# A change to a kernel

A Trainium2 kernel in raw Bass. Each change is traced through the code before it is run; then its result is given, and at the end why.

## The inputs

From the reference program:

~~~python
kernel_name = 'mk_vit_tower_d2_tok_img1024_r4_8de3d7'
~~~

The reference program's inputs, by name, type and shape:

~~~text
x: float32 [128, 3, 128, 128]
L0_tok_pixel_masks: float32 [4, 1, 168, 168]
L0_tok_conv_w: float32 [256, 3, 14, 14]
L0_tok_class_emb: float32 [256]
L0_tok_la_ln_q_g: float32 [256]
L0_tok_la_ln_q_b: float32 [256]
L0_tok_la_wq: float32 [256, 256]
L0_tok_la_ln_kv_g: float32 [256]
L0_tok_la_ln_kv_b: float32 [256]
L0_tok_la_wkv: float32 [256, 512]
L0_tok_la_proj_w: float32 [256, 256]
L0_tok_la_proj_b: float32 [256]
L0_tok_ga_ln_q_g: float32 [256]
L0_tok_ga_ln_q_b: float32 [256]
L0_tok_ga_wq: float32 [256, 256]
L0_tok_ga_ln_kv_g: float32 [256]
L0_tok_ga_ln_kv_b: float32 [256]
L0_tok_ga_wkv: float32 [256, 512]
L0_tok_ga_proj_w: float32 [256, 256]
L0_tok_ga_proj_b: float32 [256]
L0_tok_mod_w: float32 [256, 256]
L0_tok_mod_b: float32 [256]
L0_attn_Wq: float32 [256, 256]
L0_attn_bq: float32 [256]
L0_attn_Wk: float32 [256, 256]
L0_attn_bk: float32 [256]
L0_attn_Wv: float32 [256, 256]
L0_attn_bv: float32 [256]
L0_attn_Wo: float32 [256, 256]
L0_ffn_router_w: float32 [256, 8]
L0_ffn_w1: float32 [8, 256, 1024]
L0_ffn_b1: float32 [8, 1024]
L0_ffn_w2: float32 [8, 1024, 256]
L0_ffn_b2: float32 [8, 256]
L0_ffn_gamma: float32 [8, 256]
L0_ffn_beta: float32 [8, 256]
L1_attn_Wqkv: float32 [768, 256]
L1_attn_Wout: float32 [256, 256]
L1_ffn_base_W: float32 [256, 256]
L1_ffn_base_b: float32 [256]
L1_ffn_shared_A: float32 [16, 256]
L1_ffn_shared_B: float32 [256, 16]
L1_ffn_routed_A: float32 [6, 16, 256]
L1_ffn_routed_B: float32 [6, 256, 16]
L1_ffn_router_W: float32 [6, 256]
L1_ffn_router_b: float32 [6]
~~~

## The kernel

This version passes the check below. Parts that the changes do not touch are left out, as marked.

~~~python
from contextlib import ExitStack
import concourse.bass as bass
from concourse import mybir
ALU = mybir.AluOpType
ACT = mybir.ActivationFunctionType
AX = mybir.AxisListType.X
F32 = mybir.dt.float32
F32R = mybir.dt.float32r
U32 = mybir.dt.uint32
P = 128
C = 256
CH = C // P
NW = 9
NP = 9
KC = 5
KREST = 588 - 4 * P
GRP = 3
H8, DH8 = 8, 32
H16, D16 = 16, 16
T = NW + 1
QKV = 3 * C
E, FF = 8, 1024
FC = FF // P
BT = 2
NB = T // BT
BW = BT * P
PIECES = 8
E6, R16 = 6, 16
LOW = (E6 + 1) * R16
ZW = LOW + E6
NEG4 = -4.0e9
VECS = ["la_ln_q_g", "la_ln_q_b", "la_ln_kv_g", "la_ln_kv_b", "ga_ln_q_g", "ga_ln_q_b", "ga_ln_kv_g", "ga_ln_kv_b"]
LAQ, LAKV, GAQ, GAKV = 0, 4, 8, 12
ROWS = ["la_proj_b", "mod_b", "ga_proj_b", "class_emb"]
def earlier(k, cycle, slots=2):
    return slots if k >= slots else k + cycle - (k + ((cycle - 1 - k) // slots) * slots)
def vision_tower(nc, d, out):
    ctx = ExitStack()
    with ctx:
        def sb(name, shape, dt=F32, scope=None):
            return (scope or ctx).enter_context(nc.sbuf_tensor(name, shape, dt))
        sems = {}
        def sem(name):
            if name not in sems:
                sems[name] = ctx.enter_context(nc.semaphore(name))
            return sems[name]
        pair = [ctx.enter_context(nc.psum_tensor(f"banks{2 * i}", [P, 2, 512], F32)) for i in range(4)]
        def bank(i, a=0, b=C):
            return pair[i // 2][:, i % 2, a:b]
        h = sb("h", [P, T * C])
        ident = sb("ident", [P, P])
        iota = sb("iota", [P, 8])
        stats = [sb(f"stats{i}", [P, T, 6]) for i in range(2)]
        mv = [sb(f"mv{i}", [P, T, 2]) for i in range(2)]
        veps = [sb(f"veps{i}", [P, T]) for i in range(2)]
        mhalf = sb("mhalf", [P, 10])
# ... lines 57 to 59 left out
        def h_at(t, n=1):
            return h[:, t * C:(t + n) * C]
# ... lines 62 to 105 left out
        att = ExitStack()
        a_w = [sb(f"a_w{i}", [P, CH, QKV], F32, att) for i in range(2)]
        a_wo = [sb(f"a_wo{i}", [P, CH, C], F32, att) for i in range(2)]
        a_bias = sb("a_bias", [P, QKV], F32, att)
        a_xn = sb("a_xn", [P, 2, C], F32, att)
        a_xT = sb("a_xT", [P, 2, C], F32, att)
        a_qkv = sb("a_qkv", [P, T, QKV], F32, att)
        a_prod = sb("a_prod", [P, 2, T * C], F32, att)
        a_s = sb("a_s", [P, T * T * H16], F32, att)
        a_p = sb("a_p", [P, T * T * H16], F32, att)
        a_max = sb("a_max", [P, T * H16], F32, att)
        a_den = sb("a_den", [P, T * H16], F32, att)
        a_rden = sb("a_rden", [P, T * H16], F32, att)
        a_o = sb("a_o", [P, T * C], F32, att)
# ... lines 120 to 185 left out
        def phase(eng, n):
            eng.drain().then_inc(sem("phase_ended"), 1)
            eng.wait_ge(sem("phase_ended"), 5 * n)
        def mm3(pe, dst, a, b, start, stop):
            pe.matmul(dst, a[0], b[0], start=start, stop=False)
            pe.matmul(dst, a[0], b[1], start=False, stop=False)
            return pe.matmul(dst, a[1], b[0], start=False, stop=stop)
        def mm_rows(pe, dst, aT, w, a, b):
            for c in range(CH):
                last = pe.matmul(dst, aT[:, c * P:(c + 1) * P], w[:, c, a:b], start=(c == 0), stop=(c == CH - 1))
            return last
        def turn(pe, dst, src):
            for c in range(CH):
                last = pe.transpose(dst[:, c * P:(c + 1) * P], src[:, c * P:(c + 1) * P], ident[:, :])
            return last
        class Chain:
            def __init__(self, eng, name):
                self.eng, self.sem, self.n = eng, sem(name), 0
# ... lines 204 to 207 left out
        LN = ["class", "attention 0", "experts", "attention 1", "low rank"]
        def ln_place(which):
            return NW + LN.index(which), 1 - LN.index(which) % 2
        def inverse_std(pool, n, i=0):
            pool.wait_ge(sem("var_made"), n + 1)
            pool.tensor_tensor(rstd[i][:, :], veps[i][:, :], mhalf[:, :], ALU.pow).then_inc(sem("rstd_made"), 1)
        def shift_of(dve, n, i=0):
            dve.wait_ge(sem("rstd_made"), n + 1)
            dve.scalar_tensor_tensor(out=nmr[i][:, :], in0=mv[i][:, :, 0], scalar=-1.0, in1=rstd[i][:, :],
                                     op0=ALU.mult, op1=ALU.mult).then_inc(sem("nmr_made"), 1)
        def tile_stats(dve, which, t, src):
            n, i = ln_place(which)
            dve.bn_stats(stats[i][:, t, :], src).then_inc(sem(f"stats_made{i}"), 1)
            dve.wait_ge(sem(f"stats_made{i}"), T * stats_before(which) + t + 1)
            dve.tensor_copy(spare[:, 0:1], spare[:, 1:2]).then_inc(sem("spacer"), 1)
            dve.bn_aggr(mv[i][:, t, :], stats[i][:, t, :]).then_inc(sem(f"aggr_made{i}"), 1)
        def stats_before(which):
            return (0, NW, 1, NW + 1, 2)[LN.index(which)]
        def end_stats(dve, which):
            n, i = ln_place(which)
            dve.wait_ge(sem(f"aggr_made{i}"), T * (stats_before(which) + 1))
            dve.tensor_scalar(veps[i][:, :], mv[i][:, :, 1], 1e-5, None, ALU.add).then_inc(sem("var_made"), 1)
            shift_of(dve, n, i)
        def normalized_scales(act, which):
            act.wait_ge(sem("nmr_made"), NW + LN.index(which) + 1)
        def normalize(act, dst, src, t, i=0):
            return act.activation(dst, src, ACT.Identity, scale=rstd[i][:, t:t + 1], bias=nmr[i][:, t:t + 1])
        def affine(act, dst, src, v, name):
            for c in range(CH):
                act.activation(dst[:, c * P:(c + 1) * P], src[:, c * P:(c + 1) * P], ACT.Identity,
                               scale=vecs[:, v + c:v + c + 1], bias=vecs[:, v + 2 + c:v + 3 + c]).then_inc(sem(name), 1)
        def load_x(sp, n, g):
            if n > 0:
                sp.wait_ge(sem("x_lo_made"), NP * (n - 1) + GRP * g + GRP)
# ... lines 242 to 251 left out
               .then_inc(sem("x_hi_made"), 1)
        def split_x_lo(pool, n, k):
            pool.wait_ge(sem("x_hi_made"), NP * n + k + 1)
            pool.tensor_tensor(x_lo[:, k, :], xraw[:, k].rearrange("p c b -> p (c b)"), x_hi[:, k, :],
                               ALU.subtract).then_inc(sem("x_lo_made"), 1)
        def conv(pe, n, k):
            if n > 0 or k >= 2:
                pe.wait_ge(sem("pe_copied"), NP * n + k + 1 - earlier(k, NP))
            pe.wait_ge(sem("x_lo_made"), NP * n + k + 1)
            for c in range(KC):
                a = [x[:, k, c * P:(c + 1) * P] for x in (x_hi, x_lo)]
                last = mm3(pe, bank(k % 2), a, (wc_hi[:, c, :], wc_lo[:, c, :]), c == 0, c == KC - 1)
            last.then_inc(sem("conv_done"), 1)
# ... lines 265 to 267 left out
                act.wait_ge(sem("summed"), (NP - 1) * n)
# ... lines 269 to 276 left out
                dve.wait_ge(sem("summed"), (NP - 1) * n + k - 1)
            if k:
                dve.tensor_tensor(red_sum[:, :], pe_sb[:, 0:C] if k == 1 else red_sum[:, :],
                                  pe_sb[:, k * C:(k + 1) * C], ALU.add).then_inc(sem("summed"), 1)
# ... lines 281 to 284 left out
            dve.wait_ge(sem("summed"), (NP - 1) * (n + 1))
# ... lines 286 to 309 left out
        def split_xT_lo(dve, n, k):
            dve.wait_ge(sem("xg_hi_made"), NP * n + k + 1)
            dve.tensor_tensor(xg_lo[:, k % 2, :], bank(2 + k % 2), xg_hi[:, k % 2, :], ALU.subtract)\
               .then_inc(sem("xg_lo_made"), 1)
# ... lines 314 to 332 left out
        def turn_red(pe, n):
            pe.wait_ge(sem("redn_made"), n + 1)
            turn(pe, bank(6), redn).then_inc(sem("redT_done"), 1)
# ... lines 336 to 340 left out
        def project_q(pe, n):
            pe.wait_ge(sem("redT_made"), CH * (n + 1))
            mm_rows(pe, bank(7), redT, w_q, 0, C).then_inc(sem("q_done"), 1)
# ... lines 344 to 348 left out
        def by_head(x):
            return x[:, 0:NP * H8].rearrange("p (k h) -> p h k", k=NP)
        def by_key(x, slots=NP):
            return x[:, 0:slots * H8].rearrange("p (k h) -> p k h", k=slots)
        def over_keys(x):
            return x.unsqueeze(1).broadcast_to([P, NP, H8])
        def slots_of(n):
            return NP + 1 if n < NW else NP
# ... lines 357 to 376 left out
            dve.wait_ge(sem("exp_made"), n + 1)
# ... lines 378 to 396 left out
        def exponent(act, n):
            act.wait_ge(sem("score_made"), n + 1)
            act.activation(pr[:, :], sc[:, 0:NP * H8], ACT.Exp).then_inc(sem("exp_made"), 1)
# ... lines 400 to 440 left out
        EARLY = 5
# ... lines 442 to 539 left out
            def norm(s):
                normalize(act, xn[:, (s - 1) * C:s * C], local[:, (s - 1) * C:s * C], s - 1, 1).then_inc(sem("ga_xn_made"), 1)
# ... lines 542 to 562 left out
        def copy_gkv(act, s):
            act.wait_ge(sem("kv_done"), NP * NW + s)
            act.activation(kv_sb[:, s - 1, :], bank(4 + s % 2, 0, 2 * C), ACT.Copy).then_inc(sem("kv_copied"), 1)
        def local_stats(dve, n):
            dve.wait_ge(sem("local_made"), n + 1)
            tile_stats(dve, "class", n, local[:, n * C:(n + 1) * C])
# ... lines 569 to 591 left out
            dve.tensor_tensor(h_at(s - 1), bank(6 + s % 2), rows[:, C:2 * C], ALU.add).then_inc(sem("patch_made"), 1)
            dve.wait_ge(sem("patch_made"), s)
            tile_stats(dve, "attention 0", s - 1, h_at(s - 1))
        ENDS = {"w_loaded": 48, "qkv_made": 2 * T, "pool_prod_made": 12, "pool_prod_used": 12,
                "s_made": 1, "exp_made": 1, "p_made": 1}
        def seen(layer, name, count):
            return count + layer * ENDS.get(name, T)
        def keys(layer, t):
            return T if layer == 0 else t + 1
        def on_pool(layer, t):
            return t % 2 == 1 or t == 4
        def of_query(x, t, layer, ns):
            return x[:, t * T * H16:(t * T + ns) * H16]
        def score_products(eng, layer, t, dst):
            ns = keys(layer, t)
            return eng.tensor_tensor(dst[:, 0:ns * C].rearrange("p (s c) -> p s c", s=ns), a_qkv[:, 0:ns, C:2 * C],
                                     a_qkv[:, t, 0:C].unsqueeze(1).broadcast_to([P, ns, C]), ALU.mult)
        def value_products(eng, layer, t, dst):
            ns = keys(layer, t)
            return eng.tensor_tensor(dst[:, 0:ns * C].rearrange("p (s h d) -> p s h d", s=ns, d=D16),
                                     a_qkv[:, 0:ns, 2 * C:3 * C].rearrange("p s (h d) -> p s h d", d=D16),
                                     of_query(a_p, t, layer, ns).rearrange("p (s h) -> p s h", s=ns).unsqueeze(3)
                                     .broadcast_to([P, ns, H16, D16]), ALU.mult)
        def pool_attention(pool, layer):
            inverse_std(pool, *ln_place(f"attention {layer}"))
            n = 0
            for make, ready in ((score_products, False), (value_products, True)):
                if ready:
                    pool.wait_ge(sem("a_p_made"), seen(layer, "p_made", 1))
                for t in range(T):
                    if on_pool(layer, t):
                        if not ready:
                            pool.wait_ge(sem("a_qkv_made"), seen(layer, "qkv_made", 2 * keys(layer, t)))
                        if n:
                            pool.wait_ge(sem("a_pool_prod_used"), seen(layer, "pool_prod_used", n))
                        make(pool, layer, t, a_prod[:, 1, :]).then_inc(sem("a_pool_prod_made"), 1)
                        n += 1
        def pe_attention(pe, layer):
            w, wo = a_w[layer], a_wo[layer]
            pe.wait_ge(sem("a_w_loaded"), seen(layer, "w_loaded", 48 if layer == 0 else 32))
            def turn_x(t):
                pe.wait_ge(sem("a_xn_made"), seen(layer, "xn_made", t + 1))
                if t >= 2:
                    pe.wait_ge(sem("a_xT_made"), seen(layer, "xT_made", t - 1))
                turn(pe, bank(t % 2), a_xn[:, t % 2, :]).then_inc(sem("a_turned"), 1)
            def turn_o(t):
                pe.wait_ge(sem("a_o_made"), seen(layer, "o_made", t + 1))
                if t >= 2:
                    pe.wait_ge(sem("a_oT_made"), seen(layer, "oT_made", t - 1))
                turn(pe, bank(t % 2), a_o[:, t * C:(t + 1) * C]).then_inc(sem("a_o_turned"), 1)
            turn_x(0)
            for t in range(T):
                if t + 1 < T:
                    turn_x(t + 1)
                pe.wait_ge(sem("a_xT_made"), seen(layer, "xT_made", t + 1))
                if t >= 2:
                    pe.wait_ge(sem("a_qkv_made"), seen(layer, "qkv_made", 2 * (t - 1)))
                mm_rows(pe, bank(2 + t % 2, 0, 2 * C), a_xT[:, t % 2, :], w, 0, 2 * C)
                mm_rows(pe, bank(4 + t % 2), a_xT[:, t % 2, :], w, 2 * C, 3 * C).then_inc(sem("a_qkv_done"), 1)
            for t in range(T):
                turn_o(t)
                pe.wait_ge(sem("a_oT_made"), seen(layer, "oT_made", t + 1))
                if t >= 2:
                    pe.wait_ge(sem("a_h_made"), seen(layer, "h_made", t - 1))
                mm_rows(pe, bank(6 + t % 2), a_oT[:, t % 2, :], wo, 0, C).then_inc(sem("a_o_done"), 1)
        def act_attention(act, layer):
            normalized_scales(act, f"attention {layer}")
            def norm(t):
                if t >= 2:
                    act.wait_ge(sem("a_turned"), seen(layer, "turned", t - 1))
                normalize(act, a_xn[:, t % 2, :], h_at(t), t).then_inc(sem("a_xn_made"), 1)
            norm(0)
            norm(1)
            for t in range(T):
                act.wait_ge(sem("a_turned"), seen(layer, "turned", t + 1))
                if t >= 2:
                    act.wait_ge(sem("a_qkv_done"), seen(layer, "qkv_done", t - 1))
                act.activation(a_xT[:, t % 2, :], bank(t % 2), ACT.Copy).then_inc(sem("a_xT_made"), 1)
                if t + 2 < T:
                    norm(t + 2)
                if layer == 1 and t:
                    copy_qkv(act, t - 1)
            if layer == 1:
                copy_qkv(act, T - 1)
            act.wait_ge(sem("a_s_made"), seen(layer, "s_made", 1))
            act.activation(a_p[:, :], a_s[:, :], ACT.Exp, scale=D16 ** -0.5).then_inc(sem("a_exp_made"), 1)
            for t in range(T):
                act.wait_ge(sem("a_o_turned"), seen(layer, "o_turned", t + 1))
                if t >= 2:
                    act.wait_ge(sem("a_o_done"), seen(layer, "o_done", t - 1))
                act.activation(a_oT[:, t % 2, :], bank(t % 2), ACT.Copy).then_inc(sem("a_oT_made"), 1)
        def copy_qkv(act, t):
            act.wait_ge(sem("a_qkv_done"), seen(1, "qkv_done", t + 1))
            act.activation(a_qkv[:, t, 0:2 * C], bank(2 + t % 2, 0, 2 * C), ACT.Copy).then_inc(sem("a_qkv_made"), 1)
            act.activation(a_qkv[:, t, 2 * C:3 * C], bank(4 + t % 2), ACT.Copy).then_inc(sem("a_qkv_made"), 1)
        def dve_attention(dve, layer):
            link = Chain(dve, f"a{layer}_link")
            end_stats(dve, f"attention {layer}")
            if layer == 0:
                dve.wait_ge(sem("a_w_loaded"), seen(layer, "w_loaded", 48))
                for t in range(T):
                    dve.wait_ge(sem("a_qkv_done"), seen(layer, "qkv_done", t + 1))
                    dve.tensor_tensor(a_qkv[:, t, 0:2 * C], bank(2 + t % 2, 0, 2 * C), a_bias[:, 0:2 * C], ALU.add)\
                       .then_inc(sem("a_qkv_made"), 1)
                    dve.tensor_tensor(a_qkv[:, t, 2 * C:3 * C], bank(4 + t % 2), a_bias[:, 2 * C:3 * C], ALU.add)\
                       .then_inc(sem("a_qkv_made"), 1)
            else:
                link(dve.memset(a_s[:, :], NEG4))
            pooled = 0
            for t in range(T):
                dve.wait_ge(sem("a_qkv_made"), seen(layer, "qkv_made", 2 * keys(layer, t)))
                ns = keys(layer, t)
                slot = a_prod[:, int(on_pool(layer, t)), 0:ns * C]
                if on_pool(layer, t):
                    pooled += 1
                    dve.wait_ge(sem("a_pool_prod_made"), seen(layer, "pool_prod_made", pooled))
                else:
                    link(score_products(dve, layer, t, a_prod[:, 0, :]))
                st = of_query(a_s, t, layer, ns)
                ins = dve.tensor_reduce(st, slot.rearrange("p (x d) -> p x d", d=D16), AX, ALU.add)
                if on_pool(layer, t):
                    ins.then_inc(sem("a_pool_prod_used"), 1)
                    dve.wait_ge(sem("a_pool_prod_used"), seen(layer, "pool_prod_used", pooled))
                else:
                    link(ins)
                if layer == 1:
                    link(dve.tensor_scalar(st, st, -40.0, 40.0, ALU.max, ALU.min))
            s4 = a_s[:, :].rearrange("p (t s h) -> p t s h", t=T, s=T)
            p4 = a_p[:, :].rearrange("p (t s h) -> p t s h", t=T, s=T)
            if layer == 0:
                link(dve.memset(s4[:, 0, T - 1, :], NEG4))
                link(dve.memset(s4[:, T - 1, 0, :], NEG4))
            th = lambda x: x[:, :].rearrange("p (t h) -> p t h", t=T)
            over_s = lambda x: th(x).unsqueeze(2).broadcast_to([P, T, T, H16])
            link(dve.tensor_reduce(th(a_max), s4.rearrange("p t s h -> p t h s"), AX, ALU.max))
            dve.tensor_tensor(s4, s4, over_s(a_max), ALU.subtract).then_inc(sem("a_s_made"), 1)
            dve.wait_ge(sem("a_exp_made"), seen(layer, "exp_made", 1))
            link(dve.tensor_reduce(th(a_den), p4.rearrange("p t s h -> p t h s"), AX, ALU.add))
            link(dve.reciprocal(a_rden[:, :], a_den[:, :]))
            dve.tensor_tensor(p4, p4, over_s(a_rden), ALU.mult).then_inc(sem("a_p_made"), 1)
            dve.wait_ge(sem("a_p_made"), seen(layer, "p_made", 1))
            for t in range(T):
                ns = keys(layer, t)
                slot = a_prod[:, int(on_pool(layer, t)), 0:ns * C]
                if on_pool(layer, t):
                    pooled += 1
                    dve.wait_ge(sem("a_pool_prod_made"), seen(layer, "pool_prod_made", pooled))
                else:
                    link(value_products(dve, layer, t, a_prod[:, 0, :]))
                dve.tensor_reduce(a_o[:, t * C:(t + 1) * C], slot.rearrange("p (s c) -> p c s", s=ns), AX, ALU.add)\
                   .then_inc(sem("a_o_made"), 1)
                dve.wait_ge(sem("a_o_made"), seen(layer, "o_made", t + 1))
                if on_pool(layer, t):
                    dve.sem_inc(sem("a_pool_prod_used"), 1)
                if t >= 2:
                    add_o(dve, layer, t - 2)
            add_o(dve, layer, T - 2)
            add_o(dve, layer, T - 1)
        def add_o(dve, layer, t):
            dve.wait_ge(sem("a_o_done"), seen(layer, "o_done", t + 1))
            dve.tensor_tensor(h_at(t), bank(6 + t % 2), h_at(t), ALU.add).then_inc(sem("a_h_made"), 1)
            dve.wait_ge(sem("a_h_made"), seen(layer, "h_made", t + 1))
            tile_stats(dve, "experts" if layer == 0 else "low rank", t, h_at(t))
        def top_two(dve, link, x, t8, ti, tf, count):
# ... lines 756 to 761 left out
            link(dve.tensor_copy(tf[:, :, :], ti[:, :, 0:2]))
        def spread(dve, link, tf, w, hots, dst, n):
            for j in range(2):
                link(dve.tensor_tensor(hots[:, j], iota[:, 0:n].unsqueeze(1).broadcast_to([P, T, n]),
# ... lines 766 to 768 left out
        STEPS = 2 * NB * FC
        LAG = 2
        START = {"gelu_made": 2, "hid_made": 2, "down_made": FC, "res_made": 2, "gm_made": 2}
        def made(name, count):
            return count + START.get(name, 0)
        def where(j):
            par, r = divmod(j, NB * FC)
            b, fc = divmod(r, FC)
            return par, b, fc, par * NB + b
# ... lines 778 to 837 left out
        def load_expert(sp, e):
            rows_of = slice(e * P, (e + 1) * P)
            sp.dma_start(w1raw[e % 2][:, :], d["w1"][rows_of, :]).then_inc(sem(f"w_loaded{e % 2}"), 16)
            sp.dma_start(w2raw[e % 2][:, :], d["w2"][rows_of, :]).then_inc(sem(f"w_loaded{e % 2}"), 16)
# ... lines 842 to 847 left out
        def piece(j):
            r = j % (NB * FC)
            return r // 4 if r % 4 == 2 and r // 4 < PIECES else None
# ... lines 851 to 869 left out
            def norm(t):
                normalize(act, x2[:, t * C:(t + 1) * C], h_at(t), t, 1).then_inc(sem("x2_made"), 1)
# ... lines 872 to 882 left out
            def copy_gT(t):
                act.wait_ge(sem("g_turned"), t + 1)
                act.activation(gT[:, t, :], bank(6, 0, P)[0:E, :], ACT.Copy).then_inc(sem("gT_made"), 1)
# ... lines 886 to 916 left out
            def block_scale(ep, blk):
                pool.wait_ge(sem("bvar_made"), 2 * NB * ep + blk + 1)
                pool.tensor_tensor(brs[:, :], bve[:, :], mhalf[:, 0:BT], ALU.pow).then_inc(sem("brstd_made"), 1)
# ... lines 920 to 1067 left out
            def norm(t):
                if t >= 2:
                    act.wait_ge(sem("z_turned"), t - 1)
                normalize(act, z_xn[:, t % 2, :], h_at(t), t, 1).then_inc(sem("z_xn_made"), 1)
# ... lines 1072 to 1120 left out
        def _(sp):
            sp.dma_start(wc_raw[:, 0:4, :], d["conv_main"].rearrange("p (c n) -> p c n", c=4)).then_inc(sem("wc_loaded"), 16)
            sp.wait_ge(sem("pads_zeroed"), 2)
            sp.dma_start(wc_raw[0:KREST, 4, :], d["conv_rest"]).then_inc(sem("wc_loaded"), 16)
            for g in range(NP // GRP):
                load_x(sp, 0, g)
            two = lambda name: d[name].rearrange("(c p) n -> p c n", p=P)
            sp.dma_start(wkv_raw[:, :, :], two("la_wkv")).then_inc(sem("wkv_loaded"), 16)
            sp.dma_start(vecs[:, :], d["vecs"]).then_inc(sem("wkv_loaded"), 16)
            sp.dma_start(rows[:, :], d["rows"].broadcast_to([P, len(ROWS) * C])).then_inc(sem("wkv_loaded"), 16)
            for dst, name in ((w_q, "la_wq"), (w_proj, "la_proj_w"), (w_mod, "mod_w"), (w_gq, "ga_wq"),
                              (w_gkv, "ga_wkv"), (w_gproj, "ga_proj_w")):
                sp.dma_start(dst[:, :, :], two(name)).then_inc(sem("tok_w_loaded"), 16)
            with sp.Fori(1, NW) as n:
                for g in range(NP // GRP):
                    load_x(sp, n, g)
            phase(sp, 1)
            for layer in range(2):
                sp.dma_start(a_w[layer][:, :, :], two(f"qkv_w{layer}")).then_inc(sem("a_w_loaded"), 16)
                sp.dma_start(a_wo[layer][:, :, :], two(f"o_w{layer}")).then_inc(sem("a_w_loaded"), 16)
                if layer == 0:
                    for e in range(2):
                        load_expert(sp, e)
                    sp.dma_start(a_bias[:, :], d["qkv_b"].broadcast_to([P, QKV])).then_inc(sem("a_w_loaded"), 16)
                    phase(sp, 2)
                    sp.dma_start(w_rt[:, :, :], two("router_w")).then_inc(sem("moe_small_loaded"), 16)
                    sp.dma_start(beta[:, :], d["beta"]).then_inc(sem("moe_small_loaded"), 16)
                    for e in range(2):
                        load_vectors(sp, e)
                    for e in range(2, E):
                        sp.wait_ge(sem("w_lo_made"), PIECES * (e - 1))
                        load_expert(sp, e)
                        sp.wait_ge(sem("y_added"), NB * (e - 1))
                        load_vectors(sp, e)
                    phase(sp, 3)
            phase(sp, 4)
            sp.dma_start(z_w[:, :, :], two("z_w")).then_inc(sem("z_loaded"), 16)
            sp.dma_start(z_b[:, :], d["z_b"]).then_inc(sem("z_loaded"), 16)
            sp.dma_start(z_base[:, :, :], two("base_w")).then_inc(sem("z_loaded"), 16)
            sp.dma_start(z_rows[:, :], d["z_rows"].broadcast_to([P, C + E6])).then_inc(sem("z_loaded"), 16)
            for t in range(T):
                sp.wait_ge(sem("z_out_made"), t + 1)
                sp.dma_start(out[:, t, :], z_o[:, t, :]).then_inc(sem("stored"), 16)
            sp.wait_ge(sem("stored"), 16 * T)
        @block.gpsimd
        def _(pool):
            pool.memset(ident[:, :], 0.0).then_inc(sem("ident_zeroed"), 1)
            pool.memset(mhalf[:, :], -0.5).then_inc(sem("consts_made"), 1)
            pool.memset(xraw[:, :, 4, :], 0.0).then_inc(sem("pads_zeroed"), 1)
            pool.wait_ge(sem("ident_zeroed"), 1)
            pool.affine_select(out=ident[:, :], in_=ident[:, :], compare_op=ALU.not_equal, fill=1.0,
                               base=0, pattern=[[-1, P]], channel_multiplier=1).then_inc(sem("consts_made"), 1)
            pool.iota(iota[:, :], pattern=[[1, 8]], base=0, channel_multiplier=0,
                      allow_small_or_imprecise_dtypes=True).then_inc(sem("consts_made"), 1)
            for k in range(NP):
                split_x_lo(pool, 0, k)
            pool.wait_ge(sem("consts_made"), 1)
            inverse_std(pool, 0)
            for k in range(EARLY):
                split_x_lo(pool, 1, k)
            round_pool(pool, 0, True, False, False)
            for n in range(1, NW - 2):
                round_pool(pool, n, False, False, False)
            round_pool(pool, NW - 2, False, False, True)
            round_pool(pool, NW - 1, False, True, False)
            value_prod(pool, NW - 1)
            inverse_std(pool, *ln_place("class"))
            value_prod(pool, NW)
            phase(pool, 1)
            pool_attention(pool, 0)
            phase(pool, 2)
            pool_experts(pool)
            phase(pool, 3)
            pool_attention(pool, 1)
            phase(pool, 4)
            inverse_std(pool, *ln_place("low rank"))
        @block.tensor
        def _(pe):
            pe.wait_ge(sem("consts_made"), 3)
            pe.wait_ge(sem("wc_made"), 2)
            for k in range(NP):
                conv(pe, 0, k)
            pe.wait_ge(sem("bias_columns"), CH)
            mm_rows(pe, bank(4, 0, 2 * C), aggT, wkv_raw, 0, 2 * C).then_inc(sem("kvb_done"), 1)
            pe.wait_ge(sem("wkv_lo_made"), CH)
            pe.wait_ge(sem("kvb_made"), 1)
            pe.wait_ge(sem("tok_w_loaded"), 96)
            round_pe(pe, 0, True, False)
            for n in range(1, NW - 1):
                round_pe(pe, n, False, False)
            round_pe(pe, NW - 1, False, True)
            turn_agg(pe, NW - 1)
            project_agg(pe, NW - 1)
            pe_global(pe)
            phase(pe, 1)
            pe_attention(pe, 0)
            phase(pe, 2)
            pe_experts(pe)
            phase(pe, 3)
            pe_attention(pe, 1)
            phase(pe, 4)
            pe_lora(pe)
        @block.scalar
        def _(act):
            act.wait_ge(sem("wc_loaded"), 32)
            act.activation(wc_hi[:, :, :], wc_raw[:, :, :], ACT.Copy).then_inc(sem("wc_made"), 1)
            for k in range(NP):
                split_x_hi(act, 0, k)
                if k >= 2:
                    copy_pe(act, 0, k - 2)
            for k in (NP - 2, NP - 1):
                copy_pe(act, 0, k)
            for k in range(EARLY):
                split_x_hi(act, 1, k)
            act.wait_ge(sem("wkv_scaled"), 2)
            for c in range(CH):
                act.activation(wkv_hi[:, c, :], wkv_raw[:, c, :], ACT.Copy).then_inc(sem("wkv_hi_made"), 1)
            round_act(act, 0, True, False, False)
            for n in range(1, NW - 2):
                round_act(act, n, False, False, False)
            round_act(act, NW - 2, False, False, True)
            round_act(act, NW - 1, False, True, False)
            exponent(act, NW - 1)
            copy_aggT(act, NW - 1)
            act_global(act)
            phase(act, 1)
            act_attention(act, 0)
            phase(act, 2)
            act_experts(act)
            phase(act, 3)
            act_attention(act, 1)
            phase(act, 4)
            act_lora(act)
        @block.vector
        def _(dve):
            dve.memset(wc_raw[:, 4, :], 0.0).then_inc(sem("pads_zeroed"), 1)
            dve.memset(spare[:, :], 0.0).then_inc(sem("ones_made"), 1)
            dve.memset(attn[:, NP * H8:], 1.0).then_inc(sem("ones_made"), 1)
            dve.wait_ge(sem("wc_made"), 1)
            dve.tensor_tensor(wc_lo[:, :, :], wc_raw[:, :, :], wc_hi[:, :, :], ALU.subtract).then_inc(sem("wc_made"), 1)
            dve.wait_ge(sem("ones_made"), 2)
            dve.wait_ge(sem("wkv_loaded"), 48)
            for c in range(CH):
                dve.tensor_copy(aggT[:, c * P:(c + 1) * P], vecs[:, LAKV + 2 + c:LAKV + 3 + c].broadcast_to([P, P]))\
                   .then_inc(sem("bias_columns"), 1)
            for k in range(NP):
                measure(dve, 0, k)
            reduce_window(dve, 0)
            dve.wait_ge(sem("kvb_done"), 1)
            dve.tensor_copy(kv_sb[:, NP, :], bank(4, 0, 2 * C)).then_inc(sem("kvb_made"), 1)
            dve.wait_ge(sem("kvb_made"), 1)
            for c in range(CH):
                dve.tensor_scalar(wkv_raw[:, c, :], wkv_raw[:, c, :], vecs[:, LAKV + c:LAKV + c + 1], None, ALU.mult)\
                   .then_inc(sem("wkv_scaled"), 1)
            shift_of(dve, 0)
            dve.wait_ge(sem("wkv_hi_made"), CH)
            for c in range(CH):
                dve.tensor_tensor(wkv_lo[:, c, :], wkv_raw[:, c, :], wkv_hi[:, c, :], ALU.subtract)\
                   .then_inc(sem("wkv_lo_made"), 1)
            round_dve(dve, 0, True, False)
            for n in range(1, NW - 1):
                round_dve(dve, n, False, False)
            round_dve(dve, NW - 1, False, True)
            score(dve, NW - 1)
            weigh(dve, NW - 1)
            aggregate(dve, NW - 1)
            add_local(dve, NW - 1)
            dve_global(dve)
            phase(dve, 1)
            dve_attention(dve, 0)
            phase(dve, 2)
            dve_experts(dve)
            phase(dve, 3)
            dve_attention(dve, 1)
            phase(dve, 4)
            dve_lora(dve)
def kernel(**inputs):
# ... lines 1298 to 1332 left out
    for name, value in arrays.items():
        feed[f"in_{name}"] = tidy(value)
        d[name] = nc.dram_tensor(f"in_{name}", value.shape, F32, kind="ExternalInput").ap()
    out = nc.dram_tensor("out_h", (P, T, C), F32, kind="ExternalOutput").ap()
# ... lines 1337 to 1339 left out
~~~

## The check

Each version is built for the chip and then run in the instruction-level simulator with its race detector on. The run must end, and the outputs must be finite and agree with the reference within bounds. A version can fail by a data race, a semaphore race, a deadlock, NaN or inf, wrong values, a read of memory that it has not written, or a refusal by the build. The simulator fills memory that was never written with NaN and refuses most reads of bytes that still belong to an earlier tile.

## Change 1, to the kernel above

~~~diff
--- before.py
+++ after.py
@@ -50,6 +50,7 @@
         h = sb("h", [P, T * C])
         ident = sb("ident", [P, P])
         iota = sb("iota", [P, 8])
+        pick = sb("pick", [64, P], F32R)
         stats = [sb(f"stats{i}", [P, T, 6]) for i in range(2)]
         mv = [sb(f"mv{i}", [P, T, 2]) for i in range(2)]
         veps = [sb(f"veps{i}", [P, T]) for i in range(2)]
@@ -106,11 +107,12 @@
         att = ExitStack()
         a_w = [sb(f"a_w{i}", [P, CH, QKV], F32, att) for i in range(2)]
         a_wo = [sb(f"a_wo{i}", [P, CH, C], F32, att) for i in range(2)]
-        a_bias = sb("a_bias", [P, QKV], F32, att)
+        a_bias = sb("a_bias", [64, QKV], F32, att)
+        bias_r = sb("bias_r", [64, QKV], F32R, att)
         a_xn = sb("a_xn", [P, 2, C], F32, att)
         a_xT = sb("a_xT", [P, 2, C], F32, att)
         a_qkv = sb("a_qkv", [P, T, QKV], F32, att)
-        a_prod = sb("a_prod", [P, 2, T * C], F32, att)
+        a_prod = sb("a_prod", [P, 4, T * C], F32, att)
         a_s = sb("a_s", [P, T * T * H16], F32, att)
         a_p = sb("a_p", [P, T * T * H16], F32, att)
         a_max = sb("a_max", [P, T * H16], F32, att)
@@ -592,53 +594,96 @@
             dve.tensor_tensor(h_at(s - 1), bank(6 + s % 2), rows[:, C:2 * C], ALU.add).then_inc(sem("patch_made"), 1)
             dve.wait_ge(sem("patch_made"), s)
             tile_stats(dve, "attention 0", s - 1, h_at(s - 1))
-        ENDS = {"w_loaded": 48, "qkv_made": 2 * T, "pool_prod_made": 12, "pool_prod_used": 12,
-                "s_made": 1, "exp_made": 1, "p_made": 1}
+        ENDS = {"w_loaded": 48, "qkv_made": 2 * T, "s_made": 2, "exp_made": 2, "p_made": 2}
+        HALF = T // 2
+        VALUES_ON_POOL = (0, 2, 5, 8)
+        SUMS_ON_DVE = (1, 3, 6, 9)
         def seen(layer, name, count):
             return count + layer * ENDS.get(name, T)
         def keys(layer, t):
             return T if layer == 0 else t + 1
-        def on_pool(layer, t):
-            return t % 2 == 1 or t == 4
-        def of_query(x, t, layer, ns):
-            return x[:, t * T * H16:(t * T + ns) * H16]
-        def score_products(eng, layer, t, dst):
-            ns = keys(layer, t)
-            return eng.tensor_tensor(dst[:, 0:ns * C].rearrange("p (s c) -> p s c", s=ns), a_qkv[:, 0:ns, C:2 * C],
-                                     a_qkv[:, t, 0:C].unsqueeze(1).broadcast_to([P, ns, C]), ALU.mult)
-        def value_products(eng, layer, t, dst):
-            ns = keys(layer, t)
-            return eng.tensor_tensor(dst[:, 0:ns * C].rearrange("p (s h d) -> p s h d", s=ns, d=D16),
-                                     a_qkv[:, 0:ns, 2 * C:3 * C].rearrange("p s (h d) -> p s h d", d=D16),
-                                     of_query(a_p, t, layer, ns).rearrange("p (s h) -> p s h", s=ns).unsqueeze(3)
-                                     .broadcast_to([P, ns, H16, D16]), ALU.mult)
+        def score_jobs(layer, t):
+            jobs = [("row", t + 1, t % 3 == 2 if layer == 0 else t % 2 == 1)]
+            if layer == 0 and t:
+                jobs.append(("column", t, True))
+            return jobs
+        def pool_jobs(layer):
+            return [(t, kind, n) for t in range(T) for kind, n, pooled in score_jobs(layer, t) if pooled]
+        def of_query(x, t, n):
+            return x[:, t * T * H16:(t * T + n) * H16]
+        def score_products(eng, kind, t, n, slot):
+            first, second = (C, 0) if kind == "row" else (0, C)
+            return eng.tensor_tensor(slot[:, 0:n * C].rearrange("p (s c) -> p s c", s=n), a_qkv[:, 0:n, first:first + C],
+                                     a_qkv[:, t, second:second + C].unsqueeze(1).broadcast_to([P, n, C]), ALU.mult)
+        def score_place(kind, t, n):
+            s4 = a_s[:, :].rearrange("p (t s h) -> p t s h", t=T, s=T)
+            return s4[:, t, 0:n, :] if kind == "row" else s4[:, 0:n, t, :]
+        def value_products(eng, layer, t, slot):
+            n = keys(layer, t)
+            return eng.tensor_tensor(slot[:, 0:n * C].rearrange("p (s h d) -> p s h d", s=n, d=D16),
+                                     a_qkv[:, 0:n, 2 * C:3 * C].rearrange("p s (h d) -> p s h d", d=D16),
+                                     of_query(a_p, t, n).rearrange("p (s h) -> p s h", s=n).unsqueeze(3)
+                                     .broadcast_to([P, n, H16, D16]), ALU.mult)
+        VALUES_ON_DVE = [t for t in range(T) if t not in VALUES_ON_POOL]
+        def value_slot(t):
+            if t in VALUES_ON_POOL:
+                return a_prod[:, 2 + VALUES_ON_POOL.index(t) % 2, :]
+            return a_prod[:, VALUES_ON_DVE.index(t) % 2, :]
+        def wait_value_slot(eng, layer, t):
+            mine = VALUES_ON_POOL if t in VALUES_ON_POOL else VALUES_ON_DVE
+            i = mine.index(t)
+            if i >= 2:
+                eng.wait_ge(sem("a_o_turned"), seen(layer, "o_turned", mine[i - 2] + 1))
         def pool_attention(pool, layer):
             inverse_std(pool, *ln_place(f"attention {layer}"))
-            n = 0
-            for make, ready in ((score_products, False), (value_products, True)):
-                if ready:
-                    pool.wait_ge(sem("a_p_made"), seen(layer, "p_made", 1))
-                for t in range(T):
-                    if on_pool(layer, t):
-                        if not ready:
-                            pool.wait_ge(sem("a_qkv_made"), seen(layer, "qkv_made", 2 * keys(layer, t)))
-                        if n:
-                            pool.wait_ge(sem("a_pool_prod_used"), seen(layer, "pool_prod_used", n))
-                        make(pool, layer, t, a_prod[:, 1, :]).then_inc(sem("a_pool_prod_made"), 1)
-                        n += 1
+            jobs = pool_jobs(layer)
+            before = len(pool_jobs(0)) * layer
+            for i, (t, kind, n) in enumerate(jobs):
+                pool.wait_ge(sem("a_qkv_made"), seen(layer, "qkv_made", 2 * t + 1))
+                if i >= 2:
+                    pool.wait_ge(sem("a_pool_prod_used"), before + i - 1)
+                score_products(pool, kind, t, n, a_prod[:, 2 + i % 2, :]).then_inc(sem("a_pool_prod_made"), 1)
+            for t in VALUES_ON_POOL:
+                if t in (VALUES_ON_POOL[0], VALUES_ON_POOL[2]):
+                    pool.wait_ge(sem("a_p_made"), seen(layer, "p_made", 1 + t // HALF))
+                wait_value_slot(pool, layer, t)
+                value_products(pool, layer, t, value_slot(t)).then_inc(sem("a_pool_values_made"), 1)
         def pe_attention(pe, layer):
             w, wo = a_w[layer], a_wo[layer]
             pe.wait_ge(sem("a_w_loaded"), seen(layer, "w_loaded", 48 if layer == 0 else 32))
+            if layer == 0:
+                pe.wait_ge(sem("ones_made"), 5)
+                pe.wait_ge(sem("bias_split"), 2)
             def turn_x(t):
                 pe.wait_ge(sem("a_xn_made"), seen(layer, "xn_made", t + 1))
                 if t >= 2:
                     pe.wait_ge(sem("a_xT_made"), seen(layer, "xT_made", t - 1))
                 turn(pe, bank(t % 2), a_xn[:, t % 2, :]).then_inc(sem("a_turned"), 1)
+            def project(dst, t, a, b):
+                if layer == 0:
+                    pe.matmul(dst, pick[:, :], bias_r[:, a:b], start=True, stop=False)
+                for c in range(CH):
+                    last = pe.matmul(dst, a_xT[:, t % 2, c * P:(c + 1) * P], w[:, c, a:b],
+                                     start=(layer == 1 and c == 0), stop=(c == CH - 1))
+                return last
             def turn_o(t):
-                pe.wait_ge(sem("a_o_made"), seen(layer, "o_made", t + 1))
                 if t >= 2:
                     pe.wait_ge(sem("a_oT_made"), seen(layer, "oT_made", t - 1))
-                turn(pe, bank(t % 2), a_o[:, t * C:(t + 1) * C]).then_inc(sem("a_o_turned"), 1)
+                if t in SUMS_ON_DVE:
+                    pe.wait_ge(sem("a_o_made"), len(SUMS_ON_DVE) * layer + SUMS_ON_DVE.index(t) + 1)
+                    turn(pe, bank(t % 2), a_o[:, t * C:(t + 1) * C]).then_inc(sem("a_o_turned"), 1)
+                    return
+                if t in VALUES_ON_POOL:
+                    pe.wait_ge(sem("a_pool_values_made"), len(VALUES_ON_POOL) * layer + VALUES_ON_POOL.index(t) + 1)
+                else:
+                    summed = [q for q in VALUES_ON_DVE if q not in SUMS_ON_DVE]
+                    pe.wait_ge(sem("a_dve_values_made"), len(summed) * layer + summed.index(t) + 1)
+                ns = keys(layer, t)
+                for c in range(CH):
+                    for k in range(ns):
+                        last = pe.matmul(bank(t % 2, c * P, (c + 1) * P), value_slot(t)[:, k * C + c * P:k * C + (c + 1) * P],
+                                         ident[:, :], start=(k == 0), stop=(k == ns - 1))
+                last.then_inc(sem("a_o_turned"), 1)
             turn_x(0)
             for t in range(T):
                 if t + 1 < T:
@@ -646,20 +691,28 @@
                 pe.wait_ge(sem("a_xT_made"), seen(layer, "xT_made", t + 1))
                 if t >= 2:
                     pe.wait_ge(sem("a_qkv_made"), seen(layer, "qkv_made", 2 * (t - 1)))
-                mm_rows(pe, bank(2 + t % 2, 0, 2 * C), a_xT[:, t % 2, :], w, 0, 2 * C)
-                mm_rows(pe, bank(4 + t % 2), a_xT[:, t % 2, :], w, 2 * C, 3 * C).then_inc(sem("a_qkv_done"), 1)
-            for t in range(T):
-                turn_o(t)
+                project(bank(2 + t % 2, 0, 2 * C), t, 0, 2 * C)
+                project(bank(4 + t % 2), t, 2 * C, 3 * C).then_inc(sem("a_qkv_done"), 1)
+            def project_o(t):
                 pe.wait_ge(sem("a_oT_made"), seen(layer, "oT_made", t + 1))
                 if t >= 2:
                     pe.wait_ge(sem("a_h_made"), seen(layer, "h_made", t - 1))
                 mm_rows(pe, bank(6 + t % 2), a_oT[:, t % 2, :], wo, 0, C).then_inc(sem("a_o_done"), 1)
+            for t in range(T):
+                turn_o(t)
+                if t:
+                    project_o(t - 1)
+            project_o(T - 1)
         def act_attention(act, layer):
             normalized_scales(act, f"attention {layer}")
             def norm(t):
                 if t >= 2:
                     act.wait_ge(sem("a_turned"), seen(layer, "turned", t - 1))
                 normalize(act, a_xn[:, t % 2, :], h_at(t), t).then_inc(sem("a_xn_made"), 1)
+            def copy_qkv(t):
+                act.wait_ge(sem("a_qkv_done"), seen(layer, "qkv_done", t + 1))
+                act.activation(a_qkv[:, t, 0:2 * C], bank(2 + t % 2, 0, 2 * C), ACT.Copy).then_inc(sem("a_qkv_made"), 1)
+                act.activation(a_qkv[:, t, 2 * C:3 * C], bank(4 + t % 2), ACT.Copy).then_inc(sem("a_qkv_made"), 1)
             norm(0)
             norm(1)
             for t in range(T):
@@ -669,84 +722,95 @@
                 act.activation(a_xT[:, t % 2, :], bank(t % 2), ACT.Copy).then_inc(sem("a_xT_made"), 1)
                 if t + 2 < T:
                     norm(t + 2)
-                if layer == 1 and t:
-                    copy_qkv(act, t - 1)
-            if layer == 1:
-                copy_qkv(act, T - 1)
-            act.wait_ge(sem("a_s_made"), seen(layer, "s_made", 1))
-            act.activation(a_p[:, :], a_s[:, :], ACT.Exp, scale=D16 ** -0.5).then_inc(sem("a_exp_made"), 1)
+                if t:
+                    copy_qkv(t - 1)
+            copy_qkv(T - 1)
+            for g in range(2):
+                part = slice(g * HALF * T * H16, (g + 1) * HALF * T * H16)
+                act.wait_ge(sem("a_s_made"), seen(layer, "s_made", g + 1))
+                act.activation(a_p[:, part], a_s[:, part], ACT.Exp, scale=D16 ** -0.5).then_inc(sem("a_exp_made"), 1)
             for t in range(T):
                 act.wait_ge(sem("a_o_turned"), seen(layer, "o_turned", t + 1))
                 if t >= 2:
                     act.wait_ge(sem("a_o_done"), seen(layer, "o_done", t - 1))
                 act.activation(a_oT[:, t % 2, :], bank(t % 2), ACT.Copy).then_inc(sem("a_oT_made"), 1)
-        def copy_qkv(act, t):
-            act.wait_ge(sem("a_qkv_done"), seen(1, "qkv_done", t + 1))
-            act.activation(a_qkv[:, t, 0:2 * C], bank(2 + t % 2, 0, 2 * C), ACT.Copy).then_inc(sem("a_qkv_made"), 1)
-            act.activation(a_qkv[:, t, 2 * C:3 * C], bank(4 + t % 2), ACT.Copy).then_inc(sem("a_qkv_made"), 1)
+        def split_bias(dve):
+            dve.wait_ge(sem("a_w_loaded"), 48)
+            dve.tensor_copy(bias_r[:, :], a_bias[:, :]).then_inc(sem("bias_split"), 1)
+            dve.wait_ge(sem("bias_split"), 1)
+            dve.tensor_tensor(bias_r[32:64, :], a_bias[32:64, :], bias_r[32:64, :], ALU.subtract)\
+               .then_inc(sem("bias_split"), 1)
         def dve_attention(dve, layer):
             link = Chain(dve, f"a{layer}_link")
             end_stats(dve, f"attention {layer}")
             if layer == 0:
-                dve.wait_ge(sem("a_w_loaded"), seen(layer, "w_loaded", 48))
-                for t in range(T):
-                    dve.wait_ge(sem("a_qkv_done"), seen(layer, "qkv_done", t + 1))
-                    dve.tensor_tensor(a_qkv[:, t, 0:2 * C], bank(2 + t % 2, 0, 2 * C), a_bias[:, 0:2 * C], ALU.add)\
-                       .then_inc(sem("a_qkv_made"), 1)
-                    dve.tensor_tensor(a_qkv[:, t, 2 * C:3 * C], bank(4 + t % 2), a_bias[:, 2 * C:3 * C], ALU.add)\
-                       .then_inc(sem("a_qkv_made"), 1)
+                split_bias(dve)
             else:
                 link(dve.memset(a_s[:, :], NEG4))
-            pooled = 0
-            for t in range(T):
-                dve.wait_ge(sem("a_qkv_made"), seen(layer, "qkv_made", 2 * keys(layer, t)))
-                ns = keys(layer, t)
-                slot = a_prod[:, int(on_pool(layer, t)), 0:ns * C]
-                if on_pool(layer, t):
+            pooled = len(pool_jobs(0)) * layer
+            mine = 0
+            late = []
+            def clip(kind, t, n):
+                if layer == 1:
+                    st = score_place(kind, t, n)
+                    link(dve.tensor_scalar(st, st, -40.0, 40.0, ALU.max, ALU.min))
+            def add_up(kind, t, n, slot):
+                return dve.tensor_reduce(score_place(kind, t, n), slot[:, 0:n * C].rearrange(
+                    "p (s h d) -> p s h d", s=n, d=D16), AX, ALU.add)
+            for t in range(T + 1):
+                if t < T:
+                    dve.wait_ge(sem("a_qkv_made"), seen(layer, "qkv_made", 2 * t + 1))
+                    for kind, n, on_pool in score_jobs(layer, t):
+                        if not on_pool:
+                            slot = a_prod[:, mine % 2, :]
+                            mine += 1
+                            link(score_products(dve, kind, t, n, slot))
+                            link(add_up(kind, t, n, slot))
+                            clip(kind, t, n)
+                for kind, at, n, slot in late:
                     pooled += 1
-                    dve.wait_ge(sem("a_pool_prod_made"), seen(layer, "pool_prod_made", pooled))
-                else:
-                    link(score_products(dve, layer, t, a_prod[:, 0, :]))
-                st = of_query(a_s, t, layer, ns)
-                ins = dve.tensor_reduce(st, slot.rearrange("p (x d) -> p x d", d=D16), AX, ALU.add)
-                if on_pool(layer, t):
-                    ins.then_inc(sem("a_pool_prod_used"), 1)
-                    dve.wait_ge(sem("a_pool_prod_used"), seen(layer, "pool_prod_used", pooled))
-                else:
-                    link(ins)
-                if layer == 1:
-                    link(dve.tensor_scalar(st, st, -40.0, 40.0, ALU.max, ALU.min))
+                    dve.wait_ge(sem("a_pool_prod_made"), pooled)
+                    add_up(kind, at, n, slot).then_inc(sem("a_pool_prod_used"), 1)
+                    dve.wait_ge(sem("a_pool_prod_used"), pooled)
+                    clip(kind, at, n)
+                late = [(kind, at, n, a_prod[:, 2 + i % 2, :]) for i, (at, kind, n) in enumerate(pool_jobs(layer))
+                        if at == t]
             s4 = a_s[:, :].rearrange("p (t s h) -> p t s h", t=T, s=T)
             p4 = a_p[:, :].rearrange("p (t s h) -> p t s h", t=T, s=T)
             if layer == 0:
                 link(dve.memset(s4[:, 0, T - 1, :], NEG4))
                 link(dve.memset(s4[:, T - 1, 0, :], NEG4))
-            th = lambda x: x[:, :].rearrange("p (t h) -> p t h", t=T)
-            over_s = lambda x: th(x).unsqueeze(2).broadcast_to([P, T, T, H16])
-            link(dve.tensor_reduce(th(a_max), s4.rearrange("p t s h -> p t h s"), AX, ALU.max))
-            dve.tensor_tensor(s4, s4, over_s(a_max), ALU.subtract).then_inc(sem("a_s_made"), 1)
-            dve.wait_ge(sem("a_exp_made"), seen(layer, "exp_made", 1))
-            link(dve.tensor_reduce(th(a_den), p4.rearrange("p t s h -> p t h s"), AX, ALU.add))
-            link(dve.reciprocal(a_rden[:, :], a_den[:, :]))
-            dve.tensor_tensor(p4, p4, over_s(a_rden), ALU.mult).then_inc(sem("a_p_made"), 1)
-            dve.wait_ge(sem("a_p_made"), seen(layer, "p_made", 1))
-            for t in range(T):
-                ns = keys(layer, t)
-                slot = a_prod[:, int(on_pool(layer, t)), 0:ns * C]
-                if on_pool(layer, t):
-                    pooled += 1
-                    dve.wait_ge(sem("a_pool_prod_made"), seen(layer, "pool_prod_made", pooled))
+            def half(x, g):
+                return x[:, g * HALF * H16:(g + 1) * HALF * H16].rearrange("p (t h) -> p t h", t=HALF)
+            def over_s(x, g):
+                return half(x, g).unsqueeze(2).broadcast_to([P, HALF, T, H16])
+            for g in range(2):
+                s_g = s4[:, g * HALF:(g + 1) * HALF]
+                link(dve.tensor_reduce(half(a_max, g), s_g.rearrange("p t s h -> p t h s"), AX, ALU.max))
+                dve.tensor_tensor(s_g, s_g, over_s(a_max, g), ALU.subtract).then_inc(sem("a_s_made"), 1)
+            for g in range(2):
+                p_g = p4[:, g * HALF:(g + 1) * HALF]
+                dve.wait_ge(sem("a_exp_made"), seen(layer, "exp_made", g + 1))
+                link(dve.tensor_reduce(half(a_den, g), p_g.rearrange("p t s h -> p t h s"), AX, ALU.add))
+                link(dve.reciprocal(half(a_rden, g), half(a_den, g)))
+                dve.tensor_tensor(p_g, p_g, over_s(a_rden, g), ALU.mult).then_inc(sem("a_p_made"), 1)
+            dve.wait_ge(sem("a_p_made"), seen(layer, "p_made", 2))
+            added = 0
+            for t in VALUES_ON_DVE:
+                wait_value_slot(dve, layer, t)
+                ins = value_products(dve, layer, t, value_slot(t))
+                if t in SUMS_ON_DVE:
+                    link(ins)
+                    dve.tensor_reduce(a_o[:, t * C:(t + 1) * C],
+                                      value_slot(t)[:, 0:keys(layer, t) * C].rearrange("p (s c) -> p c s", c=C), AX, ALU.add)\
+                       .then_inc(sem("a_o_made"), 1)
                 else:
-                    link(value_products(dve, layer, t, a_prod[:, 0, :]))
-                dve.tensor_reduce(a_o[:, t * C:(t + 1) * C], slot.rearrange("p (s c) -> p c s", s=ns), AX, ALU.add)\
-                   .then_inc(sem("a_o_made"), 1)
-                dve.wait_ge(sem("a_o_made"), seen(layer, "o_made", t + 1))
-                if on_pool(layer, t):
-                    dve.sem_inc(sem("a_pool_prod_used"), 1)
-                if t >= 2:
-                    add_o(dve, layer, t - 2)
-            add_o(dve, layer, T - 2)
-            add_o(dve, layer, T - 1)
+                    ins.then_inc(sem("a_dve_values_made"), 1)
+                while added < t - 3:
+                    add_o(dve, layer, added)
+                    added += 1
+            for t in range(added, T):
+                add_o(dve, layer, t)
         def add_o(dve, layer, t):
             dve.wait_ge(sem("a_o_done"), seen(layer, "o_done", t + 1))
             dve.tensor_tensor(h_at(t), bank(6 + t % 2), h_at(t), ALU.add).then_inc(sem("a_h_made"), 1)
@@ -1141,7 +1205,7 @@
                 if layer == 0:
                     for e in range(2):
                         load_expert(sp, e)
-                    sp.dma_start(a_bias[:, :], d["qkv_b"].broadcast_to([P, QKV])).then_inc(sem("a_w_loaded"), 16)
+                    sp.dma_start(a_bias[:, :], d["qkv_b"].broadcast_to([64, QKV])).then_inc(sem("a_w_loaded"), 16)
                     phase(sp, 2)
                     sp.dma_start(w_rt[:, :, :], two("router_w")).then_inc(sem("moe_small_loaded"), 16)
                     sp.dma_start(beta[:, :], d["beta"]).then_inc(sem("moe_small_loaded"), 16)
@@ -1258,7 +1322,10 @@
             dve.memset(attn[:, NP * H8:], 1.0).then_inc(sem("ones_made"), 1)
             dve.wait_ge(sem("wc_made"), 1)
             dve.tensor_tensor(wc_lo[:, :, :], wc_raw[:, :, :], wc_hi[:, :, :], ALU.subtract).then_inc(sem("wc_made"), 1)
-            dve.wait_ge(sem("ones_made"), 2)
+            dve.memset(pick[:, :].bitcast(F32), 0.0).then_inc(sem("ones_made"), 1)
+            dve.wait_ge(sem("ones_made"), 3)
+            for row in (0, 32):
+                dve.memset(pick[row:row + 1, :].bitcast(F32), 1.0).then_inc(sem("ones_made"), 1)
             dve.wait_ge(sem("wkv_loaded"), 48)
             for c in range(CH):
                 dve.tensor_copy(aggT[:, c * P:(c + 1) * P], vecs[:, LAKV + 2 + c:LAKV + 3 + c].broadcast_to([P, P]))\
~~~

### Trace

1. Hunks in order:
   - New `pick` [64,128] F32R.
   - `a_bias` shrinks to 64 partitions, `bias_r` is new, and `a_prod` goes from 2 to 4 slots.
   - `ENDS` changes. `score_jobs`, `pool_jobs`, `score_place` and the value-slot helpers replace `on_pool`.
   - `pool_attention` uses slots 2 and 3, and `a_pool_values_made` is new.
   - `pe_attention` adds the bias by a matmul into banks 2..5 and sums values by matmul into banks 0/1. `project_o` is delayed by one tile.
   - `act_attention` copies qkv in both layers and splits Exp in two.
   - `dve_attention` gets `split_bias`, late pooled reductions, half softmaxes and delayed `add_o`.
   - The DMA of `a_bias` covers 64 partitions. `ones_made` now ends at 5.

2. Space. Growth per partition is 20480 (`a_prod`) + 3072 (`bias_r`) + 512 (`pick`) = 24064 bytes. The printed attention buffers sum to 123264 bytes: weights 16384, biases 6144, xn/xT 4096, qkv 30720, prod 40960, s/p 12800, three small ones 1920, o 10240. Expert and other tensors are in omitted lines, so no total can be formed. Nothing printed shows an overflow of about 208 KiB.

3. `pick`. Does a one-row memset race the zero memset? The zeroing is the third increment and `dve.wait_ge(sem("ones_made"), 3)` stands before the rows 0 and 32. PE waits for 5, so all of it is written. Earlier increments come from the same engine, so the old threshold 2 keeps its meaning.

4. `bias_r`. `split_bias` waits 48: w, wo and bias DMAs, three times 16. Layer 1 loads are issued only after `phase(sp, 3)`, so 48 is unambiguous. The copy writes all 64 rows, then `bias_split` 1 is awaited, and rows 32..63 become the remainder. Both inputs start at partition 32, one quadrant. PE waits for 2. `pick` selects row 0 (high) and row 32 (remainder), with zeros times finite rows elsewhere. The sum is the bias at nearly fp32 precision. The F32R view of a memset made through `bitcast(F32)` holds 0.0 and 1.0, exact in any rounding; whether the builder objects to that producer is something the Trainium skill does not say.

5. Accumulation. In layer 0 each bias matmul has `start=True` over at most 512 columns (one 2 KiB bank), and later ones have `start=(layer == 1 and c == 0)`, false. M is 128 in all of them, so all quadrants are covered. In layer 1, c == 0 starts. K=64 followed by K=128 into one bank both start at row 0, and the skill page "TensorE: Matmul & The Clock Gate" says matmuls complete in program order.

6. Act/PE loop. PE trip t waits `qkv_made` 2(t-1), needing `copy_qkv(t-2)`, which ACT does in its trip t-1. That trip waits `turned` t and `qkv_done` t-1, both before PE trip t's projection. At t=2: 2 copies, from ACT trip 1, needing `qkv_done` 1. At t=9: 16, from ACT trip 8. No cycle.

7. Scores. ACT increments qk first, so 2t+1 means q and k for tiles 0..t. Layer 0 row t fills s=0..t; column t fills rows 0..t-1 at s=t using queries `a_qkv[:, 0:n, 0:C]` and key t. Together they cover all 100 cells. Two corner cells are then set to `NEG4`. Layer 1 rows n=t+1 sit over the initial memset.

8. Pool jobs. Layer 0: columns t=1..9 and rows 2, 5, 8 give 12; layer 1 gives 5. Job i uses slot 2+i%2 and waits `before + i - 1` uses, i.e. job i-2 read. For i=2: 1. For i=11: 10. Layer 1, i=2: 13, whose `before` is 12. DVE treats the jobs of t in trip t+1 in the same list order, and `range(T + 1)` reaches those of tile 9. At most two jobs share one t, so Pool is never required to be further ahead. Counts agree with no `seen` needed.

9. V of tile 9. The score wait now ends at 19, while its V copy is increment 20. Is the value product unordered with it? `a_p_made` follows `a_exp_made`, whose Exp is issued after `copy_qkv(T - 1)` on ACT. The skill page "PSUM — Partial Sum Buffer" gives ScalarE a strict FIFO queue and says engine-attached updates fire on completion. The chain V copy, Exp, normalisation, value product closes this.

10. Softmax halves. `s_made`, `exp_made` and `p_made` give 2 per layer, matching `ENDS`. Half 0 is columns 0..799 of `a_s`, half 1 the rest, disjoint. Pool waits 1 for tiles 0 and 2, and 2 from tile 5, matching t // 5. DVE waits for 2 before its first product.

11. Value slots. Pool tiles 0,2,5,8 use slots 2,3,2,3; tile 5 waits `o_turned` 1, tile 8 waits 3. DVE tiles 1,3,4,6,7,9 use 0,1,0,1,0,1; waits are 2,4,5,7 for 4,6,7,9. Tile 4 over tile 1's slot: `o_turned` 2 implies `a_o_made` 1, hence the reduce has finished. Tile 7 over tile 4's slot: 5 means PE has read it. Pool's first value write over score slots follows `a_p_made`, after all uses.

12. PE sums. Each column half is a group `start=(k == 0)`; group c=1 starts only after c=0 stopped, and clearing bits leaves its data. The product with `ident` transposes each 128 block and adds over keys. Reads are limited to ns*C, which the product wrote. Banks 0/1: tile t waits `oT_made` t-1; tile 0 follows `xT_made` 10 from the first loop.

13. Deadlock by `add_o`. DVE adds 0 after tile 4, 1 and 2 after 6, 3 after 7, 4 and 5 after 9. PE order is turn 0, turn 1, P0, turn 2, P1, and so on.
    - DVE tile 6 needs turn 3, behind P1 only.
    - DVE tile 7 needs turn 4, behind P2, which wants `h_made` 1: done after tile 4.
    - DVE tile 9 needs turn 6, behind P4, which wants 3: done after tile 6.
    - `add_o(5)` needs P5, behind turn 6, wanting 4: done after tile 7.
    - P9 wants 8, supplied by the final loop.
    - Turn 5 and turn 8 need Pool, which waits only on turns 1 and 3.
    Every wait can be met.

14. Counters across layers: `a_o_made` 4, `a_pool_values_made` 4, `a_dve_values_made` 2 (tiles 4, 7) per layer, used as such by PE. The removed DVE wait on `a_o_made` protected a PE reader that has its own wait. The body of `Chain.__call__` is left out and is not guessed at.

15. No fault is found. The riskiest access is the value product reading tile 9's V, closed by the Exp issued after `copy_qkv(T - 1)`. Residual risk lies in the F32R operand check and the unseen space total. The forecast is that the version passes.

Verdict before the run: it passes the check (chance of passing: 80 in 100).

### Result

The version passed the check.

## Why change 1 passed

A near version failed with a data race:

~~~text
RaceCondition: Serialization hazard (Pool instruction with Q7 core 0 writing SBUF partitions 32-47 then Pool instruction with Q7 core 2 writing SBUF partitions 32-47): the earlier instruction is Pool instruction #13 and engine Pool is only synchronized with Pool instructions through #11 when the current instruction issues; two Q7 cores both reading, or both writing, the same 16 SBUF partitions at the same time can corrupt data and hang the Pool engine (seen on trn2 hardware). Make the Pool engine wait for the earlier instruction's completion before it issues the current one.
Earlier instruction:
[cut]
~~~

From that version to this one:

~~~diff
--- before.py
+++ after.py
@@ -653,4 +653,5 @@
             pe.wait_ge(sem("a_w_loaded"), seen(layer, "w_loaded", 48 if layer == 0 else 32))
             if layer == 0:
+                pe.wait_ge(sem("ones_made"), 5)
                 pe.wait_ge(sem("bias_split"), 2)
             def turn_x(t):
@@ -1236,8 +1237,4 @@
             pool.iota(iota[:, :], pattern=[[1, 8]], base=0, channel_multiplier=0,
                       allow_small_or_imprecise_dtypes=True).then_inc(sem("consts_made"), 1)
-            pool.memset(pick[:, :].bitcast(F32), 0.0).then_inc(sem("consts_made"), 1)
-            pool.wait_ge(sem("consts_made"), 4)
-            for row in (0, 32):
-                pool.memset(pick[row:row + 1, :].bitcast(F32), 1.0).then_inc(sem("consts_made"), 1)
             for k in range(NP):
                 split_x_lo(pool, 0, k)
@@ -1264,5 +1261,5 @@
         @block.tensor
         def _(pe):
-            pe.wait_ge(sem("consts_made"), 6)
+            pe.wait_ge(sem("consts_made"), 3)
             pe.wait_ge(sem("wc_made"), 2)
             for k in range(NP):
@@ -1326,5 +1323,8 @@
             dve.wait_ge(sem("wc_made"), 1)
             dve.tensor_tensor(wc_lo[:, :, :], wc_raw[:, :, :], wc_hi[:, :, :], ALU.subtract).then_inc(sem("wc_made"), 1)
-            dve.wait_ge(sem("ones_made"), 2)
+            dve.memset(pick[:, :].bitcast(F32), 0.0).then_inc(sem("ones_made"), 1)
+            dve.wait_ge(sem("ones_made"), 3)
+            for row in (0, 32):
+                dve.memset(pick[row:row + 1, :].bitcast(F32), 1.0).then_inc(sem("ones_made"), 1)
             dve.wait_ge(sem("wkv_loaded"), 48)
             for c in range(CH):
~~~

The delicate place is the setup of `pick`, where the single row `pick[row:row + 1, :]` with `row` 32 starts at partition 32. Here VectorE writes it. `dve.wait_ge(sem("ones_made"), 3)` puts the zero fill first, and `pe.wait_ge(sem("ones_made"), 5)` puts both row writes before the first matmul that reads `pick`.

In the near version, Pool did these memsets. By the settled counting of Q7 cores, a memset starting at partition 32 is done by core 0, while an instruction starting at partition 0 uses core 2 for partitions 32-47. The message names exactly that pair of cores, both writing. The earlier instruction, #13, is likely the row 32 memset. The later one is likely the first `split_x_lo`. `pool.wait_ge(sem("consts_made"), 4)` covers the zero fill (likely #11), but nothing printed makes Pool wait for the row memsets. The wait on `x_hi_made` in `split_x_lo` concerns ACT's work, and PE's wait for 6 does not hold Pool.

The deciding rule comes from the message. The Trainium skill's GPSIMD page agrees that consecutive Pool instructions are no barrier between cores. The pass itself does not show that the kernel is safe on a chip (not run).

The trace in hindsight. The forecast was right. Step 3 came nearest: it proved the `pick` order on VectorE and PE, but not why Pool would be unsafe for a row starting at partition 32. False or loose steps:
- Step 3: "the old threshold 2 keeps its meaning" is loose, not false. A count of 2 still stands for the first two memsets, but the printed wait on `ones_made` is now 3.
- Step 13: "which waits only on turns 1 and 3". The `o_turned` counts are 1 and 3, so the turns are those of tiles 0 and 2; Pool also waits for `a_p_made`. No cycle follows.
- Step 14: the removed wait "protected a PE reader". It held VectorE until its reduction had read the product slot; slot reuse now waits on `a_o_turned`.

The pass settles step 2's space doubt and step 4's F32R doubt for the build. Step 14's `Chain.__call__` was left out.

To carry over. When a setup write to a few partitions starts at a nonzero partition, check its engine. On Pool, the next instruction with another start partition may use a different Q7 core on the same 16 partitions, so where both write, or both read, them, Pool itself must first know the earlier one's completion, by a wait or an explicit drain.
